# A change to a kernel

A Trainium2 kernel in Tile for eight cores. Each change is traced through the code before it is run; then its result is given, and at the end why.

## The inputs

From the reference program:

~~~python
kernel_name = 'mk_conv_attn_hybrid_d2_conv_nhwc96_b0d37e'
~~~

The reference program's inputs, by name, type and shape, before any split over the cores:

~~~text
x: bfloat16 [4, 64, 64, 96]
L0_conv_ln_gamma: bfloat16 [96]
L0_conv_ln_beta: bfloat16 [96]
L0_conv_W_in: bfloat16 [96, 4896]
L0_conv_b_in: bfloat16 [4896]
L0_conv_W_out: bfloat16 [96, 96]
L0_conv_b_out: bfloat16 [96]
L1_attn_Wqkv: bfloat16 [96, 288]
L1_attn_bqkv: bfloat16 [288]
L1_attn_Wff: bfloat16 [96, 96]
L1_attn_bff: bfloat16 [96]
L1_ffn_W1: bfloat16 [384, 96]
L1_ffn_b1: bfloat16 [384]
L1_ffn_W2: bfloat16 [96, 384]
L1_ffn_b2: bfloat16 [96]
~~~

## The kernel

This version passes the check below. Lines that stand in the diff are not repeated here, as marked.

~~~python
import numpy as np
import ml_dtypes
import concourse.bass as bass
from concourse import mybir
from concourse.libnrt import get_dma_mask_from_physical, logical_to_physical_core_id
from concourse.libnrt import PhysicalAddress
BF = mybir.dt.bfloat16
F32 = mybir.dt.float32
F16 = mybir.dt.float16
U16 = mybir.dt.uint16
# ... lines 11 to 16 stand in the diff
CH = 512
NCH = T // CH
NG = 4
GRP = 512
MAGIC = float(3 * 2 ** 30)
def input_shard_spec():
    return {"x": (("core_a", "core_b"), None, None, None)}
def _tables():
    bf = np.zeros((128, 128 + 144 + 96 + 96 + 64 + 96 + 64 * 12), np.float32)
    off = {}
    pos = 0
    def put(name, arr):
        nonlocal pos
        off[name] = (pos, arr.shape[0], arr.shape[1])
        bf[: arr.shape[0], pos:pos + arr.shape[1]] = arr
        pos += arr.shape[1]
    put("ident", np.eye(128, dtype=np.float32))
    ind = np.zeros((128, 144), np.float32)
    for cg in range(3):
        for p in range(128):
            ind[p, cg * 48 + cg * 16 + p // 8] = 1.0
    put("ind", ind)
    j = -1.0 / 96.0
    jhi = float(np.float32(j).astype(ml_dtypes.bfloat16))
    put("jhi", np.full((96, 96), jhi, np.float32))
    put("jlo", np.full((96, 96), j - jhi, np.float32))
    oh = np.zeros((96, 64), np.float32)
    for k in range(8):
        oh[:, k * 8 + k] = 1.0
    put("oh", oh)
    hm = np.zeros((96, 96), np.float32)
    for h in range(6):
        hm[h * 16:(h + 1) * 16, h * 16:(h + 1) * 16] = 0.25
    put("hm", hm)
    sel = np.zeros((8, 8 * 96), np.float32)
    for k in range(8):
        sel[k, k * 96:(k + 1) * 96] = 1.0
    put("sel", sel)
    f = np.zeros((96, 288), np.float32)
    f[:, 0:96] = np.eye(96) - 1.0 / 96.0
    for c in range(96):
        g = c // 3
        f[g * 3:(g + 1) * 3, 96 + c] = 1.0 / 3.0
    f[:, 192:288] = np.eye(96)
    return bf.astype(ml_dtypes.bfloat16), off, f
def kernel(tc, ins, outs):
    nc = tc.nc
    out = outs[0]
    x = ins["x"]
# ... lines 66 to 71 stand in the diff
        tc.sbuf_pool(name="work", bufs=2) as wp,
    ):
        yo = cp.tile([H, NG * GRP], BF, name="yo")
        s1o = cp.tile([C, C], BF, name="s1o")
        gath = cp.tile([128, 8, NG, 384], BF, name="gath")
        with tc.collective(
# ... lines 78 to 100 stand in the diff
        o, r, n = off[name]
        return tabs[0:r, o:o + n]
    ident = K("ident")
    i96 = ident[0:C, 0:C]
    hb_sp = nc.sync.partition_id() % 2
    hb_pe = nc.tensor.partition_id() % 2
    NW = 3 * H + 3 * 768
    W = cp.tile([C + 1, NW], BF, name="W")
    b_in2 = b_in.rearrange("(o n) -> o n", o=1)
    big_in = W_in[:, 3 * C:].rearrange("c (k n) -> c k n", k=3)
    big_b = b_in2[:, 3 * C:].rearrange("c (k n) -> c k n", k=3)
    for base, dst in ((2 * C, 0), (0, H)):
        nc.sync.dma_start(out=W[0:C, dst:dst + H], in_=W_in[:, bass.ds(hb_sp * H + base, H)])
        nc.sync.dma_start(out=W[C:C + 1, dst:dst + H], in_=b_in2[:, bass.ds(hb_sp * H + base, H)])
    Wv = W[:, 3 * H:].rearrange("c (k n) -> c k n", k=3)
    nc.sync.dma_start(out=Wv[0:C], in_=big_in[:, :, bass.ds(hb_sp * 768, 768)])
    nc.sync.dma_start(out=Wv[C:C + 1], in_=big_b[:, :, bass.ds(hb_sp * 768, 768)])
# ... lines 118 to 132 stand in the diff
    nc.gpsimd.dma_start(out=Wqkv[C:C + 1, :], in_=ins["L1_attn_bqkv"].rearrange("(o n) -> o n", o=1))
    Wff = cp.tile([C, C], BF, name="Wff")
# ... lines 135 to 161 stand in the diff
    ysb = cp.tile([H, 2, NG * GRP], BF, name="ysb")
    tsb = cp.tile([C, NG * GRP], BF, name="tsb")
    M = cp.tile([C + 1, C], BF, name="M")
    W1T = cp.tile([C, 3, 128], F16, name="W1T")
    W2T = cp.tile([128, 3, C], F16, name="W2T")
    b1f = cp.tile([128, 3], F32, name="b1f")
    b2h = cp.tile([128, C], F16, name="b2h")
    WqT = cp.tile([C, C + 1], BF, name="WqT")
    s1 = cp.tile([C, C], BF, name="s1")
    n1 = cp.tile([C, C], BF, name="n1")
    e97 = cp.tile([1, C + 1], BF, name="e97")
    nc.vector.memset(e97[:], 0.0)
    nc.vector.memset(e97[:, C:C + 1], 1.0)
# ... lines 175 to 198 stand in the diff
    ):
        scan_phase(**{k: v for k, v in locals().items()})
    with tc.psum_pool(name="pst", bufs=1) as pst:
        tail_phase(**{k: v for k, v in locals().items() if k not in ("psb", "psm")})
# ... lines 203 to 308 stand in the diff
        for cg in range(3):
            nc.sync.dma_start(out=dbc[:, cg, :],
# ... lines 311 to 349 stand in the diff
        for arm in tc.SwitchCoreId([ET.Pool], n=128):
            r = arm.logical % 8
# ... lines 352 to 461 stand in the diff
~~~

## The check

Each version is built for the chip and then run in the instruction-level simulator with its race detector on. The run must end, and the outputs must be finite and agree with the reference within bounds. A version can fail by a data race, a semaphore race, a deadlock, NaN or inf, wrong values, a read of memory that it has not written, or a refusal by the build. The simulator fills memory that was never written with NaN and refuses most reads of bytes that still belong to an earlier tile. Tile gives a tile its slot at its first write; tiles of one tag take their slots in the order in which the code first writes them, while other ready work may be reordered; a deadlock over slots is found when the kernel is built. The race detector takes semaphore waits and drains, with what follows from them, as order. Queue order serves between TensorE's matmuls and transposes, except in the row-tile case below; on another engine it does not order a compute instruction's write after an earlier compute instruction's read, whatever the distance. It also counts as data races, when nothing orders them, two engines on one PSUM bank and 32-partition quadrant, reads included; two matmuls from different row tiles of one tiling mode into one bank and quadrant; and two Pool instructions in which different Q7 cores both read or both write the same 16 partitions, the cores being counted from each operand's start partition. A wait on an engine's compute instruction covers its earlier compute instructions. Most reads of SBUF or PSUM bytes last written under another tensor's name are refused, padding included.

## Change 1, to the kernel above

~~~diff
--- before.py
+++ after.py
@@ -11,6 +11,8 @@
 AL = mybir.AluOpType
 AF = mybir.ActivationFunctionType
 ET = mybir.EngineType
+LNEXP = "natural_log_exp_and_others"
+NU = 24
 C = 96
 H = 48
 T = 4096
@@ -66,6 +68,8 @@
     tab, off, ftab = _tables()
     tab_d = nc.inline_tensor(tab, name="tab_bf")
     ftab_d = nc.inline_tensor(ftab, name="tab_f32")
+    one_d = (nc.inline_tensor(np.ones((1, T), ml_dtypes.bfloat16), name="one_bf"),
+             nc.inline_tensor(np.ones((1, T), np.float16), name="one_hf"))
     W_in, b_in = ins["L0_conv_W_in"], ins["L0_conv_b_in"]
     with (
         tc.sbuf_pool(name="const", bufs=1) as cp,
@@ -78,23 +82,24 @@
             replica_groups=[list(range(8))],
             shared_outs=[yo[:], s1o[:], gath[:]],
             sems=6 + NG,
-        ) as cc:
-            body(nc, tc, cc, ins, out, x, tab, off, tab_d, ftab_d, W_in, b_in,
+        ) as cc, tc.manual_schedule():
+            body(nc, tc, cc, ins, out, x, tab, off, tab_d, ftab_d, one_d, W_in, b_in,
                  cp, wp, yo, s1o, gath)
 def peer(arm, rank):
     logical = arm.logical - arm.logical % 8 + rank
     phys = logical_to_physical_core_id(logical, arm.node_id_4)
     pa = PhysicalAddress.from_phys(phys, node_id=arm.node_id_4)
     return pa, get_dma_mask_from_physical(arm.pa.phys, phys)
-def body(nc, tc, cc, ins, out, x, tab, off, tab_d, ftab_d, W_in, b_in,
+def body(nc, tc, cc, ins, out, x, tab, off, tab_d, ftab_d, one_d, W_in, b_in,
          cp, wp, yo, s1o, gath):
-    nc.scalar.preload_act_table_set("natural_log_exp_and_others")
+    nc.scalar.preload_act_table_set(LNEXP)
+    tabs = cp.tile([128, tab.shape[1]], BF, name="tabs")
+    nc.sync.dma_start(out=tabs[:, 0:128], in_=tab_d[:, 0:128])
     xt = cp.tile([128, 8, 4, C], BF, name="xt")
     xv = x.rearrange("b h w c -> (b h w) c").rearrange("(m p j) c -> p m j c", p=128, j=4)
-    for i, eng in enumerate((nc.sync, nc.scalar, nc.sync, nc.scalar)):
+    for i, eng in enumerate((nc.scalar, nc.sync, nc.scalar, nc.sync)):
         eng.dma_start(out=xt[:, 2 * i:2 * i + 2], in_=xv[:, 2 * i:2 * i + 2])
-    tabs = cp.tile([128, tab.shape[1]], BF, name="tabs")
-    nc.gpsimd.dma_start(out=tabs[:], in_=tab_d[:, :])
+    nc.scalar.dma_start(out=tabs[:, 128:], in_=tab_d[:, 128:])
     ftabs = cp.tile([C, 288], F32, name="ftabs")
     nc.gpsimd.dma_start(out=ftabs[:], in_=ftab_d[:, :])
     def K(name):
@@ -118,15 +123,25 @@
     nc.sync.dma_start(out=W[0:C, 2 * H:3 * H], in_=W_in[:, bass.ds(hb_sp * H + C, H)])
     nc.sync.dma_start(out=W[C:C + 1, 2 * H:3 * H], in_=b_in2[:, bass.ds(hb_sp * H + C, H)])
     AO, BO, CO = 3 * H, 3 * H + 768, 3 * H + 1536
+    xT = cp.tile([C + 1, T], BF, name="xT")
+    xn = cp.tile([C + 1, T], F16, name="xn")
+    ua = cp.tile([C + 1, NG * GRP], BF, name="ua")
+    nc.gpsimd.dma_start(out=xT[C:C + 1, :], in_=one_d[0][:, :])
+    nc.gpsimd.dma_start(out=xn[C:C + 1, :], in_=one_d[1][:, :])
     gam8 = cp.tile([8, C], BF, name="gam8")
-    nc.scalar.dma_start(out=gam8[:], in_=ins["L0_conv_ln_gamma"].rearrange("(o n) -> o n", o=1).to_broadcast([8, C]))
+    nc.gpsimd.dma_start(out=gam8[:], in_=ins["L0_conv_ln_gamma"].rearrange("(o n) -> o n", o=1).to_broadcast([8, C]))
     betab = cp.tile([C, 1], BF, name="betab")
-    nc.scalar.dma_start(out=betab[:], in_=ins["L0_conv_ln_beta"].rearrange("(n o) -> n o", o=1))
-    Wo = cp.tile([H, 2, C], BF, name="Wo")
-    nc.sync.dma_start(out=Wo[:, 0, :], in_=ins["L0_conv_W_out"][bass.ds(hb_sp * H, H), :])
-    nc.sync.dma_start(out=Wo[:, 1, :], in_=ins["L0_conv_W_out"][bass.ds(H - hb_sp * H, H), :])
+    nc.gpsimd.dma_start(out=betab[:], in_=ins["L0_conv_ln_beta"].rearrange("(n o) -> n o", o=1))
+    w1 = cp.tile([128, 3, C], BF, name="w1")
+    nc.gpsimd.dma_start(out=w1[:], in_=ins["L1_ffn_W1"].rearrange("(b p) c -> p b c", p=128))
+    w2 = cp.tile([C, 384], BF, name="w2")
+    nc.gpsimd.dma_start(out=w2[:], in_=ins["L1_ffn_W2"][:, :])
+    b1 = cp.tile([128, 3, 1], BF, name="b1")
+    nc.gpsimd.dma_start(out=b1[:], in_=ins["L1_ffn_b1"].rearrange("(b p o) -> p b o", p=128, o=1))
+    b2 = cp.tile([128, C], BF, name="b2")
+    nc.gpsimd.dma_start(out=b2[:], in_=ins["L1_ffn_b2"].rearrange("(o n) -> o n", o=1).to_broadcast([128, C]))
     Ib = cp.tile([C + 1, C], BF, name="Ib")
-    nc.vector.tensor_copy(Ib[0:C, :], i96)
+    nc.gpsimd.dma_start(out=Ib[0:C, :], in_=tab_d[0:C, 0:C])
     nc.gpsimd.dma_start(out=Ib[C:C + 1, :], in_=ins["L0_conv_b_out"].rearrange("(o n) -> o n", o=1))
     Wqkv = cp.tile([C + 1, 288], BF, name="Wqkv")
     nc.gpsimd.dma_start(out=Wqkv[0:C, :], in_=ins["L1_attn_Wqkv"][:, :])
@@ -135,27 +150,17 @@
     nc.gpsimd.dma_start(out=Wff[:], in_=ins["L1_attn_Wff"][:, :])
     bff = cp.tile([1, C], BF, name="bff")
     nc.gpsimd.dma_start(out=bff[:], in_=ins["L1_attn_bff"].rearrange("(o n) -> o n", o=1))
-    w1 = cp.tile([128, 3, C], BF, name="w1")
-    nc.gpsimd.dma_start(out=w1[:], in_=ins["L1_ffn_W1"].rearrange("(b p) c -> p b c", p=128))
-    w2 = cp.tile([C, 384], BF, name="w2")
-    nc.gpsimd.dma_start(out=w2[:], in_=ins["L1_ffn_W2"][:, :])
-    b1 = cp.tile([128, 3, 1], BF, name="b1")
-    nc.gpsimd.dma_start(out=b1[:], in_=ins["L1_ffn_b1"].rearrange("(b p o) -> p b o", p=128, o=1))
-    b2 = cp.tile([128, C], BF, name="b2")
-    nc.gpsimd.dma_start(out=b2[:], in_=ins["L1_ffn_b2"].rearrange("(o n) -> o n", o=1).to_broadcast([128, C]))
+    nc.gpsimd.dma_start(out=ua[C:C + 1, :], in_=one_d[0][:, 0:NG * GRP])
+    Wo = cp.tile([H, 2, C], BF, name="Wo")
+    nc.sync.dma_start(out=Wo[:, 0, :], in_=ins["L0_conv_W_out"][bass.ds(hb_sp * H, H), :])
+    nc.sync.dma_start(out=Wo[:, 1, :], in_=ins["L0_conv_W_out"][bass.ds(H - hb_sp * H, H), :])
     eps = cp.tile([128, 2], F32, name="eps")
     nc.vector.memset(eps[:, 0:1], 1e-5)
     nc.vector.memset(eps[:, 1:2], 1e-3)
-    ones = cp.tile([128, 128], BF, name="ones")
+    ones = cp.tile([128, 512], BF, name="ones")
     nc.vector.memset(ones[:], 1.0)
     onef = cp.tile([1, C], F32, name="onef")
     nc.vector.memset(onef[:], 1.0)
-    xT = cp.tile([C + 1, T], BF, name="xT")
-    xn = cp.tile([C + 1, T], F16, name="xn")
-    ua = cp.tile([C + 1, NG * GRP], BF, name="ua")
-    nc.gpsimd.memset(xT[C:C + 1, :], 1.0)
-    nc.gpsimd.memset(xn[C:C + 1, :], 1.0)
-    nc.gpsimd.memset(ua[C:C + 1, :], 1.0)
     du = cp.tile([C, T + 1], F16, name="du")
     nc.vector.memset(du[:, 0:1], 0.0)
     gd = cp.tile([H, T], F16, name="gd")
@@ -175,24 +180,31 @@
     def q_mul(ap16):
         u = ap16.bitcast(U16)
         nc.vector.tensor_scalar(u, u, MAGIC, MAGIC, AL.add, AL.subtract)
-    def norm(src, dst, n, alloc, evac):
-        zc = alloc([C, n], "zc")
-        nc.tensor.matmul(zc[:], i96, src, start=True, stop=False)
-        nc.tensor.matmul(zc[:], K("jhi"), src, start=False, stop=False)
-        nc.tensor.matmul(zc[:], K("jlo"), src, start=False, stop=True)
-        sq = wp.tile([C, n], BF, name="sq2")
-        nc.scalar.activation(sq[:], zc[:], AF.Square)
-        zs = wp.tile([C, n], BF, name="zs")
-        evac(zs[:], zc[:])
-        vs = alloc([1, n], "vv")
-        nc.tensor.matmul(vs[:], ones[0:C, 0:1], sq[:], start=True, stop=True)
-        lv = wp.tile([1, n], F32, name="lv2")
-        nc.scalar.activation(lv[:], vs[:], AF.Ln, bias=eps[0:1, 0:1], scale=1.0 / 96.0)
-        rf = wp.tile([1, n], F32, name="rf2")
-        nc.scalar.activation(rf[:], lv[:], AF.Exp, scale=-0.5)
-        rb = alloc([C, n], "rb")
-        nc.tensor.matmul(rb[:], onef[:], rf[:], start=True, stop=True)
-        nc.vector.tensor_tensor(dst, zs[:], rb[:], AL.mult)
+    def norm(src, dst, n, alloc, between):
+        hold = {}
+        def one():
+            zc = alloc([C, n], "zc")
+            nc.tensor.matmul(zc[:], i96, src, start=True, stop=False)
+            nc.tensor.matmul(zc[:], K("jhi"), src, start=False, stop=False)
+            nc.tensor.matmul(zc[:], K("jlo"), src, start=False, stop=True)
+            hold["sq"] = sq = wp.tile([C, n], BF, name="sq2")
+            nc.scalar.activation(sq[:], zc[:], AF.Square)
+            hold["zs"] = zs = wp.tile([C, n], BF, name="zs")
+            nc.vector.tensor_copy(zs[:], zc[:])
+        def two():
+            vs = alloc([1, n], "vv")
+            nc.tensor.matmul(vs[:], ones[0:C, 0:1], hold["sq"][:], start=True, stop=True)
+            lv = wp.tile([1, n], F32, name="lv2", bufs=1)
+            nc.scalar.activation(lv[:], vs[:], AF.Ln, bias=eps[0:1, 0:1], scale=1.0 / 96.0)
+            hold["rf"] = rf = wp.tile([1, n], F16, name="rf2")
+            nc.scalar.activation(rf[:], lv[:], AF.Exp, scale=-0.5)
+        def three():
+            rb = alloc([C, n], "rb")
+            nc.tensor.matmul(rb[:], oneh[0:1, 0:C], hold["rf"][:], start=True, stop=True)
+            nc.vector.tensor_tensor(dst, hold["zs"][:], rb[:], AL.mult)
+        return one, two, three
+    oneh = cp.tile([1, C], F16, name="oneh")
+    nc.vector.memset(oneh[:], 1.0)
     with (
         tc.psum_pool(name="psb", bufs=2) as psb,
         tc.psum_pool(name="psm", bufs=1) as psm,
@@ -203,106 +215,105 @@
 def scan_phase(nc, tc, cc, ins, cp, wp, psb, psm, yo, s1o, xt, K, ident, i96, hb_pe, W, AO, BO, CO,
                gam8, betab, Wo, Ib, Wqkv, Wff, bff, w1, w2, b1, b2, eps, ones, xT, xn, ua, du, gd, ysb, tsb,
                M, W1T, W2T, b1f, b2h, WqT, s1, n1, e97, q_mul, norm, ftabs, **_):
-    def big(name):
-        return psb.tile([128, 2, CH], F32, name=name, tag="big")
-    def misc(shape, dt, name):
+    def big(shape, dt, name):
+        return psb.tile(shape, dt, name=name, tag="big")
+    def misc(shape, name, dt=F32):
         return psm.tile(shape, dt, name=name, tag="misc", bufs=2)
-    def ytile(shape, name):
-        return psm.tile(shape, F32, name=name, tag="y", bufs=1)
+    def warm(n):
+        p = misc([128, CH], "warm")
+        for _ in range(n):
+            nc.tensor.matmul(p[:], ones[:, 0:128], ones[:], start=True, stop=True)
+    warm(7)
     bst = cp.tile([C, 8, 6], F32, name="bst")
     for m in range(8):
-        tp = psb.tile([C, 4, 128], BF, name="tp", tag="big") if m % 2 else misc([C, 4, 128], BF, "tp")
+        tp = big([C, 4, 128], BF, "tp") if m % 2 else misc([C, 4, 128], "tp", BF)
         for j in range(4):
             nc.tensor.transpose(tp[:, j, :], xt[:, m, j, :], ident)
         nc.vector.bn_stats(bst[:, m, :], tp[:].rearrange("c j p -> c (j p)"))
         nc.scalar.copy(xT[0:C, m * CH:(m + 1) * CH].rearrange("c (p j) -> c j p", j=4), tp[:])
+    warm(8)
     st = cp.tile([C, 8], F32, name="st")
     nc.vector.bn_aggr(st[:, 0:2], bst[:].rearrange("c a b -> c (a b)"))
     nc.vector.scalar_tensor_tensor(st[:, 1:2], st[:, 0:1], st[:, 0:1], st[:, 1:2], AL.mult, AL.add)
-    gs = misc([C, 2], F32, "gs")
+    gs = misc([C, 2], "gs")
     nc.tensor.matmul(gs[:], ftabs[:, 96:192], st[:, 0:2], start=True, stop=True)
     nc.vector.tensor_copy(st[:, 2:4], gs[:])
     nc.vector.scalar_tensor_tensor(st[:, 4:5], st[:, 2:3], st[:, 2:3], st[:, 3:4], AL.mult, AL.subtract)
     nc.scalar.activation(st[:, 5:6], st[:, 4:5], AF.Ln, bias=eps[0:C, 0:1], scale=-1.0)
     nc.scalar.activation(st[:, 6:7], st[:, 5:6], AF.Exp, scale=-0.5)
     W1 = cp.tile([C + 1, C], F16, name="Wcen")
+    nc.vector.scalar_tensor_tensor(st[:, 7:8], st[:, 2:3], -1.0, st[:, 6:7], AL.mult, AL.mult)
     nc.vector.tensor_scalar(W1[0:C, :], ftabs[:, 0:96], st[:, 6:7], None, AL.mult)
-    nc.vector.scalar_tensor_tensor(st[:, 7:8], st[:, 2:3], -1.0, st[:, 6:7], AL.mult, AL.mult)
-    po = misc([1, C], F32, "po")
+    po = misc([1, C], "po")
     nc.tensor.matmul(po[:], st[:, 7:8], ftabs[:, 0:96], start=True, stop=True)
     nc.vector.tensor_copy(W1[C:C + 1, :], po[:])
     selg = cp.tile([8, 8, C], F16, name="selg")
-    nc.vector.tensor_tensor(selg[:], K("sel").rearrange("p (a b) -> p a b", a=8),
+    nc.gpsimd.tensor_tensor(selg[:], K("sel").rearrange("p (a b) -> p a b", a=8),
                             gam8[:, None, :].to_broadcast([8, 8, C]), AL.mult)
     betaf = cp.tile([C, 1], F32, name="betaf")
-    nc.vector.tensor_copy(betaf[:], betab[:])
-    z = cp.tile([C, T], F16, name="z")
+    nc.gpsimd.tensor_copy(betaf[:], betab[:])
     oh = K("oh").rearrange("p (a b) -> p a b", a=8)
-    last_exp = [None]
-    def layer_norm(lo, hi):
-        vs = psm.tile([8, CH], F32, name="vs", tag="kv", bufs=1)
-        for m in range(lo, hi):
-            zp = misc([C, CH], F32, "zp")
-            nc.tensor.matmul(zp[:], W1[:], xT[:, m * CH:(m + 1) * CH], start=True, stop=True)
-            nc.vector.tensor_copy(z[:, m * CH:(m + 1) * CH], zp[:])
-            sq = wp.tile([C, CH], BF, name="sq")
-            nc.scalar.activation(sq[:], zp[:], AF.Square)
-            nc.tensor.matmul(vs[:], oh[:, m, :], sq[:], start=(m == lo), stop=(m == hi - 1))
-        lv = wp.tile([8, CH], F32, name="lv", bufs=1)
-        nc.scalar.activation(lv[:], vs[:], AF.Ln, bias=eps[0:8, 1:2], scale=1.0 / 96.0)
-        rf = wp.tile([8, CH], F16, name="rf", bufs=1)
-        last_exp[0] = nc.scalar.activation(rf[:], lv[:], AF.Exp, scale=-0.5)
-        for m in range(lo, hi):
-            rb = misc([C, CH], F32, "rb")
-            nc.tensor.matmul(rb[:], selg[:, m, :], rf[:], start=True, stop=True)
-            sl = slice(m * CH, (m + 1) * CH)
-            nc.vector.tensor_tensor(xn[0:C, sl], z[:, sl], rb[:], AL.mult)
-            nc.vector.tensor_scalar(xn[0:C, sl], xn[0:C, sl], betaf[:], None, AL.add)
-            dup = misc([C, CH], F32, "dup")
-            nc.tensor.matmul(dup[:], W[:, 0:C], xn[:, sl], start=True, stop=True)
-            nc.scalar.copy(du[:, m * CH + 1:(m + 1) * CH + 1], dup[:])
-    def gates():
-        for m in range(8):
-            sl = slice(m * CH, (m + 1) * CH)
-            gp = misc([H, CH], F32, "gp")
-            nc.tensor.matmul(gp[:], W[:, C:C + H], xn[:, sl], start=True, stop=True)
-            gsb = wp.tile([H, CH], F16, name="gsb")
-            sg = nc.scalar.activation(gsb[:], gp[:], AF.Sigmoid)
-            tc.add_manual_dep(sg.ins, last_exp[0].ins.name,
-                              mybir.DependencyInfo(mybir.DependencyClass.NoSync, mybir.DependencyReason.DATA),
-                              reason="one activation table switch")
-            nc.vector.tensor_tensor(gd[:, sl], gsb[:], du[0:H, m * CH + 1:(m + 1) * CH + 1], AL.mult)
-    def post_weights():
-        w1h = cp.tile([128, 3, C], F16, name="w1h")
-        nc.vector.tensor_copy(w1h[:], w1[:])
-        q_mul(w1h[:])
-        w1b = cp.tile([128, 3, C], BF, name="w1b")
-        nc.vector.tensor_copy(w1b[:], w1h[:])
-        w2h = cp.tile([C, 384], F16, name="w2h")
-        nc.vector.tensor_copy(w2h[:], w2[:])
-        q_mul(w2h[:])
-        w2b = cp.tile([C, 384], BF, name="w2b")
-        nc.vector.tensor_copy(w2b[:], w2h[:])
-        for b in range(3):
-            tp = misc([C, 128], BF, "tw1")
-            nc.tensor.transpose(tp[:], w1b[:, b, :], ident)
-            nc.vector.tensor_copy(W1T[:, b, :], tp[:])
-            tp2 = misc([128, C], BF, "tw2")
-            nc.tensor.transpose(tp2[:], w2b[:, b * 128:(b + 1) * 128], i96)
-            nc.vector.tensor_copy(W2T[:, b, :], tp2[:])
-        b1h = cp.tile([128, 3], F16, name="b1h")
-        nc.vector.tensor_copy(b1h[:], b1[:, :, 0])
-        q_mul(b1h[:])
-        nc.vector.tensor_copy(b1f[:], b1h[:])
-        nc.vector.tensor_copy(b2h[:], b2[:])
-        q_mul(b2h[:])
-        tq = misc([C, C + 1], BF, "tq")
+    vs = psm.tile([8, CH], F32, name="vs", tag="kv", bufs=1)
+    for i in range(4):
+        zp = big([C, 2, CH], F32, "zp")
+        for j in range(2):
+            m = 2 * i + j
+            nc.tensor.matmul(zp[:, j, :], W1[:], xT[:, m * CH:(m + 1) * CH], start=True, stop=True)
+        sq = wp.tile([C, 2, CH], BF, name="sq")
+        nc.scalar.activation(sq[:], zp[:], AF.Square)
+        nc.vector.tensor_copy(xn[0:C, 2 * i * CH:2 * (i + 1) * CH].rearrange("c (a b) -> c a b", a=2), zp[:])
+        for j in range(2):
+            m = 2 * i + j
+            nc.tensor.matmul(vs[:], oh[:, m, :], sq[:, j, :], start=(m == 0), stop=(m == 7))
+    warm(6)
+    lv = wp.tile([8, CH], F32, name="lv", bufs=1)
+    nc.scalar.activation(lv[:], vs[:], AF.Ln, bias=eps[0:8, 1:2], scale=1.0 / 96.0)
+    rf = wp.tile([8, CH], F16, name="rf", bufs=1)
+    nc.scalar.activation(rf[:], lv[:], AF.Exp, scale=-0.5)
+    w1h = cp.tile([128, 3, C], F16, name="w1h")
+    w1b = cp.tile([128, 3, C], BF, name="w1b")
+    w2h = cp.tile([C, 384], F16, name="w2h")
+    w2b = cp.tile([C, 384], BF, name="w2b")
+    b1h = cp.tile([128, 3], F16, name="b1h")
+    for h_, o_ in ((w1h[:], w1[:]), (w2h[:], w2[:]), (b1h[:], b1[:, :, 0]), (b2h[:], b2[:])):
+        nc.vector.tensor_copy(h_, o_)
+    for h_ in (w1h, w2h, b1h, b2h):
+        q_mul(h_[:])
+    nc.vector.tensor_copy(w1b[:], w1h[:])
+    nc.vector.tensor_copy(w2b[:], w2h[:])
+    nc.vector.tensor_copy(b1f[:], b1h[:])
+    def weights(b):
+        tp = misc([C, 128], "tw1", BF)
+        nc.tensor.transpose(tp[:], w1b[:, b, :], ident)
+        nc.scalar.copy(W1T[:, b, :], tp[:])
+        tp2 = misc([128, C], "tw2", BF)
+        nc.tensor.transpose(tp2[:], w2b[:, b * 128:(b + 1) * 128], i96)
+        nc.scalar.copy(W2T[:, b, :], tp2[:])
+    def wq():
+        tq = misc([C, C + 1], "tq", BF)
         nc.tensor.transpose(tq[:], Wqkv[:, 0:C], ident[0:C + 1, 0:C + 1])
-        nc.vector.tensor_copy(WqT[:], tq[:])
-    ind = K("ind").rearrange("p (a b) -> p a b", a=3)
-    prev = [None, None, None]
-    xTv = xT[:].rearrange("c (k h w) -> c k h w", h=2, w=256)
-    def chunk(m):
+        nc.scalar.copy(WqT[:], tq[:])
+    def scale(m):
+        sl = slice(m * CH, (m + 1) * CH)
+        rb = misc([C, CH], "rb")
+        nc.tensor.matmul(rb[:], selg[:, m, :], rf[:], start=True, stop=True)
+        nc.vector.tensor_tensor(xn[0:C, sl], xn[0:C, sl], rb[:], AL.mult)
+        eng = nc.vector if m == 0 else nc.gpsimd
+        eng.tensor_scalar(xn[0:C, sl], xn[0:C, sl], 1.0, betaf[:], AL.mult, AL.add)
+    def delta(m):
+        sl = slice(m * CH, (m + 1) * CH)
+        dup = misc([C, CH], "dup")
+        nc.tensor.matmul(dup[:], W[:, 0:C], xn[:, sl], start=True, stop=True)
+        nc.scalar.copy(du[:, m * CH + 1:(m + 1) * CH + 1], dup[:])
+    def gate(m):
+        sl = slice(m * CH, (m + 1) * CH)
+        gp = misc([H, CH], "gp")
+        nc.tensor.matmul(gp[:], W[:, C:C + H], xn[:, sl], start=True, stop=True)
+        gsb = wp.tile([H, CH], F16, name="gsb")
+        nc.scalar.activation(gsb[:], gp[:], AF.Sigmoid)
+        nc.vector.tensor_tensor(gd[:, sl], gsb[:], du[0:H, m * CH + 1:(m + 1) * CH + 1], AL.mult)
+    rows = {}
+    def spread(m):
         c0 = m * CH
         dbc = wp.tile([128, 3, CH], F16, name="dbc")
         ubc = wp.tile([128, 3, CH], F16, name="ubc")
@@ -311,39 +322,48 @@
                               in_=du[cg * 16:(cg + 1) * 16, c0:c0 + CH].rearrange("(a o) t -> a o t", o=1).to_broadcast([16, 8, CH]))
             nc.sync.dma_start(out=ubc[:, cg, :],
                               in_=du[H + cg * 16:H + (cg + 1) * 16, c0 + 1:c0 + 1 + CH].rearrange("(a o) t -> a o t", o=1).to_broadcast([16, 8, CH]))
-        yp = ytile([H, CH], "yp")
-        for cg in range(3):
-            def proj(base, name):
-                p = big(name)
-                for sh in range(2):
-                    o = base + cg * 256 + sh
-                    nc.tensor.matmul(p[:, sh, :], W[:, o:o + 255:2], xn[:, c0:c0 + CH], start=True, stop=True)
-                sb = wp.tile([128, 2, CH], F16, name=name + "s")
-                nc.scalar.copy(sb[:], p[:])
-                return sb
-            a_s = proj(AO, "pa")
-            b_s = proj(BO, "pb")
-            ap_ = wp.tile([128, 2, CH], F16, name="ap_")
-            nc.vector.tensor_tensor(ap_[:], a_s[:], dbc[:, cg:cg + 1, :].to_broadcast([128, 2, CH]), AL.mult)
-            bp_ = wp.tile([128, 2, CH], F16, name="bp_")
-            nc.gpsimd.tensor_tensor(bp_[:], b_s[:], ubc[:, cg:cg + 1, :].to_broadcast([128, 2, CH]), AL.mult)
-            c_s = proj(CO, "pc")
-            g = wp.tile([128, 2, CH], BF, name="g%d" % cg)
+        rows[m] = dbc, ubc
+    ind = K("ind").rearrange("p (a b) -> p a b", a=3)
+    xTv = xT[:].rearrange("c (k h w) -> c k h w", h=2, w=256)
+    a_s, b_s, c_s, ap_, bp_, g_, cg_, yp_ = ({} for _ in range(8))
+    def proj(k):
+        m, cg = divmod(k, 3)
+        c0 = m * CH
+        for base, name, dst, bufs in ((AO, "pa", a_s, 3), (BO, "pb", b_s, 3), (CO, "pc", c_s, 4)):
+            p = big([128, 2, CH], F32, name)
             for sh in range(2):
-                init = 0.0 if m == 0 else prev[cg][:, sh, CH - 1:CH]
-                nc.vector.tensor_tensor_scan(g[:, sh, :], ap_[:, sh, :], bp_[:, sh, :], init, AL.mult, AL.add)
-            prev[cg] = g
-            cgp = wp.tile([128, 2, CH], BF, name="cgp")
-            eng = nc.gpsimd if (m * 3 + cg) % 2 == 0 else nc.vector
-            eng.tensor_tensor(cgp[:], c_s[:], g[:], AL.mult)
-            for sh in range(2):
-                nc.tensor.matmul(yp[:], ind[:, cg, :], cgp[:, sh, :],
-                                 start=(cg == 0 and sh == 0), stop=(cg == 2 and sh == 1))
-        return yp
-    def finish(m, yp):
+                o = base + cg * 256 + sh
+                nc.tensor.matmul(p[:, sh, :], W[:, o:o + 255:2], xn[:, c0:c0 + CH], start=True, stop=True)
+            dst[k] = wp.tile([128, 2, CH], F16, name=name + "s", bufs=bufs)
+            nc.scalar.copy(dst[k][:], p[:])
+    def mul_a(k):
+        m, cg = divmod(k, 3)
+        ap_[k] = wp.tile([128, 2, CH], F16, name="ap_")
+        nc.vector.tensor_tensor(ap_[k][:], a_s.pop(k)[:], rows[m][0][:, cg:cg + 1, :].to_broadcast([128, 2, CH]), AL.mult)
+    def mul_b(k):
+        m, cg = divmod(k, 3)
+        bp_[k] = wp.tile([128, 2, CH], F16, name="bp_", bufs=3)
+        nc.gpsimd.tensor_tensor(bp_[k][:], b_s.pop(k)[:], rows[m][1][:, cg:cg + 1, :].to_broadcast([128, 2, CH]), AL.mult)
+    def scan(k, sh):
+        if sh == 0:
+            g_[k] = wp.tile([128, 2, CH], BF, name="g%d" % (k % 3))
+        init = 0.0 if k < 3 else g_[k - 3][:, sh, CH - 1:CH]
+        nc.vector.tensor_tensor_scan(g_[k][:, sh, :], ap_[k][:, sh, :], bp_[k][:, sh, :], init, AL.mult, AL.add)
+    def mul_c(k):
+        cg_[k] = wp.tile([128, 2, CH], BF, name="cgp", bufs=3)
+        eng = nc.vector if k % 3 == 0 else nc.gpsimd
+        eng.tensor_tensor(cg_[k][:], c_s.pop(k)[:], g_[k][:], AL.mult)
+    def total(k):
+        m, cg = divmod(k, 3)
+        if cg == 0:
+            yp_[m] = psm.tile([H, CH], F32, name="yp", tag="y", bufs=1)
+        for sh in range(2):
+            nc.tensor.matmul(yp_[m][:], ind[:, cg, :], cg_[k][:, sh, :],
+                             start=(cg == 0 and sh == 0), stop=(cg == 2 and sh == 1))
+    def finish(m):
         c0 = m * CH
         nc.vector.tensor_tensor(ysb[:, :, m * 256:(m + 1) * 256],
-                                yp[:].rearrange("c (h w) -> c h w", h=2),
+                                yp_[m][:].rearrange("c (h w) -> c h w", h=2),
                                 gd[:, c0:c0 + CH].rearrange("c (h w) -> c h w", h=2), AL.mult)
     def send(idx, k0, k1):
         cs = slice(k0 * 256, k1 * 256)
@@ -352,110 +372,165 @@
             pa, mask = peer(arm, r ^ 1)
             cc.remote_dma(yo[:, cs], ysb[:, 1 - r % 2, cs], remote_sem=cc.sems[idx],
                           pid=pa.pnc, routing_id=pa.rid, dma_engine_mask=mask)
+    def arrive(idx, k0, k1):
+        cs = slice(k0 * 256, k1 * 256)
         cc.wait_inc(cc.sems[idx], 16, acquire=[yo[:, cs]])
+    kvp = [None]
     def post(k0, k1):
         n = (k1 - k0) * 256
         cs = slice(k0 * 256, k1 * 256)
-        tp = misc([C, n], F32, "tps")
-        nc.tensor.matmul(tp[:], Ib[:], xTv[:, k0:k1, bass.ds(hb_pe, 1), :], start=True, stop=False)
-        nc.tensor.matmul(tp[:], Wo[:, 0, :], ysb[:, bass.ds(hb_pe, 1), cs], start=False, stop=False)
-        nc.tensor.matmul(tp[:], Wo[:, 1, :], yo[:, cs], start=False, stop=True)
-        nc.scalar.copy(tsb[:, cs], tp[:])
-        norm(tsb[:, cs], ua[0:C, cs], n, lambda sh, nm: misc(sh, F32, nm), nc.vector.tensor_copy)
-        kvt = big("kvt")
         nt = n // 128
-        for s in range(nt):
-            nc.tensor.matmul(kvt[:, s // 2, (s % 2) * 192:(s % 2) * 192 + 192],
-                             ua[:, k0 * 256 + s * 128:k0 * 256 + (s + 1) * 128], Wqkv[:, C:3 * C], start=True, stop=True)
-        kvs = wp.tile([128, 2, 384], BF, name="kvs")
-        nc.scalar.copy(kvs[:, 0:nt // 2, :], kvt[:, 0:nt // 2, 0:384])
-        for s in range(nt):
-            kk = kvs[:, s // 2, (s % 2) * 192:(s % 2) * 192 + 96]
-            vv = kvs[:, s // 2, (s % 2) * 192 + 96:(s % 2) * 192 + 192]
-            nc.tensor.matmul(kvp[:], vv, kk, start=(k0 == 0 and s == 0), stop=(k1 == 8 and s == nt - 1))
-    layer_norm(0, 2)
-    yp0 = chunk(0)
-    layer_norm(2, 8)
-    gates()
-    finish(0, yp0)
-    post_weights()
-    kvp = psm.tile([C, C], F32, name="kvp", tag="kv", bufs=1)
-    finish(1, chunk(1))
-    finish(2, chunk(2))
-    send(0, 0, 2)
-    finish(3, chunk(3))
-    post(0, 2)
-    finish(4, chunk(4))
-    send(1, 2, 4)
-    finish(5, chunk(5))
-    post(2, 4)
-    finish(6, chunk(6))
-    send(2, 4, 6)
-    finish(7, chunk(7))
-    send(3, 6, 8)
-    post(4, 6)
-    post(6, 8)
-    nc.vector.tensor_tensor(s1[:], kvp[:], K("hm"), AL.mult)
+        hold = {}
+        def first():
+            tp = misc([C, n], "tps")
+            nc.tensor.matmul(tp[:], Ib[:], xTv[:, k0:k1, bass.ds(hb_pe, 1), :], start=True, stop=False)
+            nc.tensor.matmul(tp[:], Wo[:, 0, :], ysb[:, bass.ds(hb_pe, 1), cs], start=False, stop=False)
+            nc.tensor.matmul(tp[:], Wo[:, 1, :], yo[:, cs], start=False, stop=True)
+            nc.scalar.copy(tsb[:, cs], tp[:])
+        def kv():
+            kvs = hold["kvs"] = wp.tile([128, 4, 192], BF, name="kvs")
+            for q in range(nt // 2):
+                kvt = misc([128, 384], "kvt")
+                for s in range(2):
+                    o = k0 * 256 + (2 * q + s) * 128
+                    nc.tensor.matmul(kvt[:, s * 192:(s + 1) * 192], ua[:, o:o + 128], Wqkv[:, C:3 * C],
+                                     start=True, stop=True)
+                nc.scalar.copy(kvs[:, 2 * q:2 * q + 2, :], kvt[:].rearrange("p (s e) -> p s e", s=2))
+        def outer():
+            if kvp[0] is None:
+                kvp[0] = psm.tile([C, C], F32, name="kvp", tag="kv", bufs=1)
+            kvs = hold["kvs"]
+            for s in range(nt):
+                nc.tensor.matmul(kvp[0][:], kvs[:, s, 96:192], kvs[:, s, 0:96],
+                                 start=(k0 == 0 and s == 0), stop=(k1 == 8 and s == nt - 1))
+        return [first, *norm(tsb[:, cs], ua[0:C, cs], n, misc, None), kv, outer]
+    jobs = {}
+    def at(slot, fn, *args):
+        jobs.setdefault(slot, []).append((fn, args))
+    for m in range(2, 8):
+        at(m - 2, scale, m)
+    for m in range(2, 8):
+        at(m - 1, delta, m)
+        at(3 * m - 3, spread, m)
+    for m in range(8):
+        at(m, gate, m)
+    for b in range(3):
+        at(8 + b, weights, b)
+    at(11, wq)
+    at(7, nc.scalar.preload_act_table_set, LNEXP)
+    plan = [(0, 0, 2, 8), (1, 2, 4, 14), (2, 4, 6, 20), (3, 6, 7, 23), (4, 7, 8, 25)]
+    for idx, k0, k1, s0 in plan:
+        at(s0, send, idx, k0, k1)
+        at(s0 + 1, arrive, idx, k0, k1)
+        for i, fn in enumerate(post(k0, k1)):
+            at(s0 + 2 + i, fn)
+    scale(0)
+    delta(0)
+    spread(0)
+    scale(1)
+    delta(1)
+    proj(0)
+    proj(1)
+    spread(1)
+    mul_b(0)
+    mul_a(0)
+    last = max(jobs)
+    for k in range(last + 1):
+        if 0 <= k - 2 < NU:
+            total(k - 2)
+        if k + 2 < NU:
+            proj(k + 2)
+        if k < NU:
+            scan(k, 0)
+        if k + 1 < NU:
+            mul_b(k + 1)
+            mul_a(k + 1)
+        if k < NU:
+            scan(k, 1)
+        if 0 <= k - 1 < NU:
+            mul_c(k - 1)
+        if 0 <= k - 2 < NU and (k - 2) % 3 == 2:
+            finish((k - 2) // 3)
+        for fn, args in jobs.get(k, ()):
+            fn(*args)
+    nc.vector.tensor_tensor(s1[:], kvp[0][:], K("hm"), AL.mult)
     for arm in tc.SwitchCoreId([ET.Pool], n=128):
         pa, mask = peer(arm, (arm.logical % 8) ^ 1)
         cc.remote_dma(s1o[:], s1[:], remote_sem=cc.sems[5], pid=pa.pnc, routing_id=pa.rid, dma_engine_mask=mask)
     cc.wait_inc(cc.sems[5], 16, acquire=[s1o[:]])
-    n1p = misc([C, C], F32, "n1p")
+    n1p = misc([C, C], "n1p")
     nc.tensor.matmul(n1p[:], s1[:], Wff[:], start=True, stop=False)
     nc.tensor.matmul(n1p[:], s1o[:], Wff[:], start=False, stop=True)
     nc.vector.tensor_copy(n1[:], n1p[:])
-    mp = misc([C + 1, C], F32, "mp")
+    mp = misc([C + 1, C], "mp")
     nc.tensor.matmul(mp[:], WqT[:], n1[:], start=True, stop=False)
     nc.tensor.matmul(mp[:], e97[:], bff[:], start=False, stop=True)
     nc.vector.tensor_copy(M[:], mp[:])
 def tail_phase(nc, tc, cc, out, cp, wp, pst, gath, i96, tsb, ua, M, W1T, W2T, b1f, b2h, q_mul, norm, **_):
-    for grp in range(NG):
+    ov = out.rearrange("b h w c -> b (h w c)").rearrange("b (k h q e) -> b k h q e", k=8, h=2, q=64)
+    def alloc(shape, name):
+        return pst.tile(shape, F32, name=name)
+    def group(grp):
         gs_ = slice(grp * GRP, (grp + 1) * GRP)
-        t2p = pst.tile([C, GRP], F32, name="t2p")
-        nc.tensor.matmul(t2p[:], i96, tsb[:, gs_], start=True, stop=False)
-        nc.tensor.matmul(t2p[:], M[:], ua[:, gs_], start=False, stop=True)
-        t2 = wp.tile([C, GRP], BF, name="t2")
-        nc.scalar.copy(t2[:], t2p[:])
+        t2 = wp.tile([C, GRP], BF, name="t2", bufs=4)
         xq = wp.tile([C, GRP], F16, name="xq")
-        norm(t2[:], xq[:], GRP, lambda sh, nm: pst.tile(sh, F32, name=nm), nc.vector.tensor_copy)
-        q_mul(xq[:])
-        h1 = wp.tile([128, 3, GRP], F16, name="h1", bufs=1)
-        h2 = wp.tile([128, 3, GRP], F16, name="h2")
-        for b in range(3):
-            hp = pst.tile([128, GRP], F32, name="hp", bufs=2)
-            nc.tensor.matmul(hp[:], W1T[:, b, :], xq[:], start=True, stop=True)
-            nc.scalar.copy(h1[:, b, :], hp[:])
-            nc.vector.tensor_scalar(h2[:, b, :], h1[:, b, :], b1f[:, b:b + 1], 0.0, AL.add, AL.max)
-        q_mul(h2[:])
-        yq = pst.tile([128, 4, C], F32, name="yq")
-        for j in range(4):
+        hold = {}
+        def start():
+            t2p = alloc([C, GRP], "t2p")
+            nc.tensor.matmul(t2p[:], i96, tsb[:, gs_], start=True, stop=False)
+            nc.tensor.matmul(t2p[:], M[:], ua[:, gs_], start=False, stop=True)
+            nc.scalar.copy(t2[:], t2p[:])
+        one, two, three = norm(t2[:], xq[:], GRP, alloc, None)
+        def quant():
+            three()
+            q_mul(xq[:])
+        def hidden():
+            h1 = wp.tile([128, 3, GRP], F16, name="h1", bufs=1)
+            h2 = hold["h2"] = wp.tile([128, 3, GRP], F16, name="h2")
             for b in range(3):
-                nc.tensor.matmul(yq[:, j, :], h2[:, b, j:GRP:4], W2T[:, b, :], start=(b == 0), stop=(b == 2))
-        y1 = wp.tile([128, 4, C], F16, name="y1")
-        nc.scalar.copy(y1[:], yq[:])
-        y2 = wp.tile([128, 4, C], F16, name="y2")
-        nc.vector.tensor_tensor(y2[:], y1[:], b2h[:, None, :].to_broadcast([128, 4, C]), AL.add)
-        rs = pst.tile([128, 4, C], F32, name="rs")
-        for j in range(4):
-            nc.tensor.matmul(rs[:, j, :], t2[:, j:GRP:4], i96, start=True, stop=True)
-        fin = wp.tile([128, 384], BF, name="fin", bufs=4)
-        nc.vector.tensor_tensor(fin[:].rearrange("p (a b) -> p a b", a=4), rs[:], y2[:], AL.add)
-        sem = cc.sems[6 + grp]
-        ov = out.rearrange("b h w c -> b (h w c)").rearrange("b (k h q e) -> b k h q e", k=8, h=2, q=64)
-        for arm in tc.SwitchCoreId([ET.Pool], n=128):
-            r = arm.logical % 8
-            if r == 0:
-                cnt = 0
-                for s in range(1, 8):
-                    ps = logical_to_physical_core_id(arm.logical + s, arm.node_id_4)
-                    cnt += bin(get_dma_mask_from_physical(ps, arm.pa.phys)).count("1")
-                cc.wait_inc(sem, cnt, acquire=[gath[:]])
-                for s in range(8):
-                    src = fin[:] if s == 0 else gath[:, s, grp, :]
-                    for kk in range(2):
-                        nc.gpsimd.dma_start(out=ov[s // 2, 2 * grp + kk, s % 2],
-                                            in_=src[kk * 64:(kk + 1) * 64, :])
-            else:
-                pa, mask = peer(arm, 0)
-                cc.remote_dma(gath[:, r, grp, :], fin[:], remote_sem=sem,
-                              pid=pa.pnc, routing_id=pa.rid, dma_engine_mask=mask)
+                hp = pst.tile([128, GRP], F32, name="hp", bufs=2)
+                nc.tensor.matmul(hp[:], W1T[:, b, :], xq[:], start=True, stop=True)
+                nc.scalar.copy(h1[:, b, :], hp[:])
+                nc.vector.tensor_scalar(h2[:, b, :], h1[:, b, :], b1f[:, b:b + 1], 0.0, AL.add, AL.max)
+            q_mul(h2[:])
+        def final():
+            h2 = hold["h2"]
+            yq = alloc([128, 4, C], "yq")
+            for j in range(4):
+                for b in range(3):
+                    nc.tensor.matmul(yq[:, j, :], h2[:, b, j:GRP:4], W2T[:, b, :], start=(b == 0), stop=(b == 2))
+            y1 = wp.tile([128, 4, C], F16, name="y1")
+            nc.scalar.copy(y1[:], yq[:])
+            rs = alloc([128, 4, C], "rs")
+            for j in range(4):
+                nc.tensor.matmul(rs[:, j, :], t2[:, j:GRP:4], i96, start=True, stop=True)
+            y2 = wp.tile([128, 4, C], F16, name="y2")
+            nc.vector.tensor_tensor(y2[:], y1[:], b2h[:, None, :].to_broadcast([128, 4, C]), AL.add)
+            fin = hold["fin"] = wp.tile([128, 384], BF, name="fin", bufs=4)
+            nc.vector.tensor_tensor(fin[:].rearrange("p (a b) -> p a b", a=4), rs[:], y2[:], AL.add)
+        def ship():
+            fin = hold["fin"]
+            sem = cc.sems[6 + grp]
+            for arm in tc.SwitchCoreId([ET.Pool, ET.SP], n=128):
+                r = arm.logical % 8
+                if r == 0:
+                    cnt = 0
+                    for s in range(1, 8):
+                        ps = logical_to_physical_core_id(arm.logical + s, arm.node_id_4)
+                        cnt += bin(get_dma_mask_from_physical(ps, arm.pa.phys)).count("1")
+                    cc.wait_inc(sem, cnt, acquire=[gath[:]])
+                    for s in range(8):
+                        src = fin[:] if s == 0 else gath[:, s, grp, :]
+                        for kk in range(2):
+                            nc.sync.dma_start(out=ov[s // 2, 2 * grp + kk, s % 2],
+                                              in_=src[kk * 64:(kk + 1) * 64, :])
+                else:
+                    pa, mask = peer(arm, 0)
+                    cc.remote_dma(gath[:, r, grp, :], fin[:], remote_sem=sem,
+                                  pid=pa.pnc, routing_id=pa.rid, dma_engine_mask=mask)
+        return [start, one, two, quant, hidden, final, ship]
+    stages = [group(grp) for grp in range(NG)]
+    for step in range(NG + 6):
+        for grp in range(NG):
+            if 0 <= step - grp < 7:
+                stages[grp][step - grp]()
~~~

### Trace

1. Hunks in order.
- Constants `LNEXP`, `NU = 24`.
- Inline tensors `one_d`.
- `tc.manual_schedule()` wraps the body.
- Input loads change queues; `tabs` loads in two parts.
- Ones rows of `xT`, `xn`, `ua` and the top of `Ib` come by DMA; `ones` grows to 512 columns.
- `norm` is cut into three stages with an F16 `rf2` and `oneh`.
- `scan_phase` becomes a slot table: tags `big`, `misc`, `y`, `kv`; work tiles `pas`, `pbs`, `pcs`, `bp_`, `cgp` get other `bufs`; `z` goes and `xn` holds its values; five sends on `sems[0..4]`.
- The tail is skewed over groups, and output DMAs move to `nc.sync` under `SwitchCoreId([ET.Pool, ET.SP])`.

2. First writers. `tabs[:, 0:128]` and `tabs[:, 128:]` cover all 1392 columns. `xT[C:C+1]`, `ua[C:C+1]` take bf16 ones and `xn[C:C+1]` fp16 ones, so no DMA casts. `Ib[0:C]` takes `tab_d[0:C, 0:C]`, the identity. `oneh` is memset before any stage of `norm` runs, and the closure finds it in `body`. Every new operand has a writer under its own name.

3. PSUM. `big` is [128,2,512] F32, 4 KiB, 2 banks, times 2 = 4. `misc` 2, `y` 1, `kv` 1: 8 in all. The tail has `t2p`, `zc`, `vv`, `rb`, `yq`, `rs` at one each and `hp` at two: 8. `kvt` is 384 fp32, 1536 bytes, one bank. Its two matmuls both use `start=True` on disjoint columns; the Trainium skill says that flag clears bits, not data, and neither range accumulates later. Both fit.

4. SBUF, in bytes per partition. Constants: `gath` 24576; `xT`, `xn`, `du`, `gd`, `ysb` about 40962; `xt` 6144; `W` 4896; `yo`, `ua`, `tsb` 12288; `tabs` 2784; `ones` 1024; `selg` 1536; the rest about 10800. Sum close to 105040. Work: `dbc`, `ubc` 12288; `pas`, `pbs` 12288; `pcs` 8192; `ap_` 4096; `bp_` 6144; `g0..g2` 12288; `cgp` 6144; `gsb` 2048; `sq` 4096; `lv`, `rf` 3072; `sq2`, `zs`, `lv2`, `rf2` 8192; `kvs` 3072; `t2` 4096; `xq` 2048; `h1`, `h2` 9216; `y1`, `y2`, `fin` 6144. Sum 103424. Total about 208460, against about 208 KiB. About 4.4 KB remains, and rounding of the small tiles costs well under 1 KB. Tight, but it fits.

5. Can the written order make a slot wait on a later reader? Each ring is tested against trip `k`.
- `proj(k+2)` needs the `pas` slot of `k-1`, read by `mul_a(k-1)` in trip `k-2`. `pbs` is alike.
- `pcs` has four slots: it needs `k-2`, read by `mul_c(k-2)` in trip `k-1`.
- `mul_a(k+1)` with two `ap_` slots needs `k-1`, whose two scans ran in trip `k-1`.
- `bp_` with three needs `k-2`, scanned earlier.
- `g%d` with two per name needs `k-6`; its last readers, `scan(k-3)` and `mul_c(k-6)`, are past.
- `cgp` of `k-1` needs `k-4`, read by `total(k-4)` in trip `k-2`.
- `yp` of chunk m+1 is first written in trip 3m+5; `finish(m)` is in trip 3m+4.
No ring waits forward.

6. Rows. `spread(m)` is at 3m-3 and needs slot m-2, last read by `mul_a(3m-4)` in trip 3m-5. For m=2: slot 3, last read trip 1. For m=7: slot 18, last read trip 16. Its first use, `mul_b(3m)`, is in trip 3m-1. `delta(m)` is at m-1, never later than 3m-3 for m from 2, so `du` is written.

7. `xn` in place. The LN loop stores raw values; `scale(m)` multiplies by `rb` and then adds beta on Vector or GpSimd, with `betaf` F32 and both operands in SBUF. `scale(2)` runs in slot 0, `delta(2)` in slot 1, `proj(6)` in trip 4, `gate(2)` in slot 2. `scale(7)` is slot 5, `delta(7)` slot 6, `gate(7)` slot 7. No reader sees unscaled values. `finish(0)` in trip 4 reads `gd` from slot 0. F16 rounding matches the removed `z`.

8. Sends. `finish(1)`, `(3)`, `(5)`, `(6)`, `(7)` fall in trips 7, 13, 19, 22, 25; sends in 8, 14, 20, 23, 25, the last after `finish` in the same trip. Each semaphore 0 to 4 has one increment of 16 and one wait; 5 serves `s1o`, 6 to 9 the tail, ten in all. Each core sends before its matching wait, so a pair cannot block itself.

9. Post stages. Lists have six entries: first job at 10, last `outer` at 25+7 = 32, and the loop runs through 32. At slot 28 `three` of index 3 comes before `one` of index 4. `kvp` takes the `kv` bank after `lv` read `vs`. It starts at k0 = 0 and stops at k1 = 8, in slot 32, with no other tile in that bank. `weights` and `wq` end at slot 11, before the tail needs them.

10. `warm` writes a `misc` tile that nobody reads; `ones` is memset earlier, and the next writer is TensorE too, in queue order with full rows. Square and Vector copies both read `zp` and `zc`; Tile orders two engines on one bank. Closed.

11. Tail, step 3: group 0 `three` reads `zs` of 0, then group 2 `one` takes that slot; groups run in ascending order, so the reader is written first. `xq` is written at 3+g and read at 4+g; `h2` at 4+g and 5+g; `t2` and `fin` have four slots.

12. `ship`: does an SP DMA read `gath` before the wait is met? `wait_inc(sem, cnt, acquire=[gath[:]])` declares the access, and the DMA names `gath[:, s, grp, :]`, so Tile has a dependency to carry across to SP, now one of the switch engines. The next group's acquire follows those reads by the same tracking; peers write other `grp` slices. `fin` of rank 0 is tracked as well. How the builder handles a wait on one engine and a DMA on the other inside an arm is not printed.

13. Precision: `rf2` in F16 keeps 11 bits, finer than bf16 `zs`; eps bounds it near 316. Values stay finite.

14. No fault follows from the printed lines. The riskiest new access is the SP read of `gath`, closed by `acquire=[gath[:]]`; next come the SBUF margin and the hand-set order, closed in steps 4 and 5. The forecast is that the version passes.

Verdict before the run: it passes the check (chance of passing: 77 in 100).

### Result

The version passed the check.

## Why change 1 passed

A near version deadlocked:

~~~text
concourse.bass_interp.DeadlockException: Deadlock detected!
Tile t2_2133 (needed by I-2190, InstTensorCopy from kernel.py::482) is waiting for a slot of tag 't2' (without tag= or offset=, a tile's tag is its name) of pool 'work' (bufs=3); all of that tag's slots are held by t2_2127, t2_2129, t2_2131.
Tile hp_2201 (needed by I-2202, InstMatmult from kernel.py::492) is waiting for a slot of tag 'hp' (without tag= or offset=, a tile's tag is its name) of pool 'pst' (bufs=2); all of that tag's slots are held by hp_2193, hp_2197.
If the tiles on a line above must be live at the same time, raise bufs= for their tag or give some of them another tag.
[cut]
~~~

From that version to this one:

~~~diff
--- before.py
+++ after.py
@@ -473,5 +473,5 @@
     def group(grp):
         gs_ = slice(grp * GRP, (grp + 1) * GRP)
-        t2 = wp.tile([C, GRP], BF, name="t2", bufs=3)
+        t2 = wp.tile([C, GRP], BF, name="t2", bufs=4)
         xq = wp.tile([C, GRP], F16, name="xq")
         hold = {}
~~~

The skewed tail could most easily have broken on the lifetime of `t2`. Group g runs `start` at step g, which writes `t2`, and `final` at step g+5, whose `rs` matmuls read `t2` last. At step 3 `start` of group 3 needs a fourth slot, while group 0 still needs its tile until step 5. `bufs=4` gives each of the four groups its own slot, so none is awaited.

With `bufs=3` the near version's `t2_2133`, very likely that fourth tile, waited while `t2_2127`, `t2_2129` and `t2_2131` held every slot. The second line of the message fits: step 4 writes the `hp` tiles of group 0, and the `nc.scalar.copy` that would free `hp_2193` likely stands on ScalarE behind the blocked `nc.scalar.copy(t2[:], t2p[:])`. `final` of group 0 needs `h2`, so the cycle closes.

The deciding rule comes from the message, the checker's stated slot rule and the order fixed by `tc.manual_schedule()`: tiles of one tag take slots in written order, so under a fixed written order, when all of that tag's slots are held by tiles whose last reader needs work that stands behind the waiting write on that write's engine, none of them ever frees. In the old kernel `for grp in range(NG)` finished one group's `t2` reads before writing the next, so the default two slots served.

The `gath` reads on SP hold because `acquire=[gath[:]]` makes this core's later reads wait for the count. No chip run is shown.

The trace in hindsight. The forecast was right. The step that came nearest is 11, with "`t2` and `fin` have four slots", but it never ran the lifetime of `t2` from step g to g+5; step 5 put the ring question to the scan loop only, and step 14 ranked `gath` first, then the space margin and the hand-set order, and called that order closed by step 5, which had not looked at the tail.

In step 12, `cc.wait_inc` itself runs nothing; the separate `grp` slices, which the step also names, keep the next group's data apart. That step left the handling inside an arm open, and the wait's settled meaning closes it.

The pass settles the space total of step 4, whose sums recount correctly.

To carry over. When a loop over groups is skewed into stages under a fixed written order, count for each tile the steps from its first write to its last read, and check that its tag has a slot for every group first written before that last read.
